# A change to a kernel

A Trainium2 kernel in Tile for eight cores. Each change is traced through the code before it is run; then its result is given, and at the end why.

## The inputs

From the reference program:

~~~python
kernel_name = 'mk_adj_preln_d2_adj_r2_4ad4a1'
~~~

The reference program's inputs, by name, type and shape, before any split over the cores:

~~~text
x: bfloat16 [16, 512, 384]
adj: bfloat16 [16, 512, 512]
L0_gnn_Wl: bfloat16 [2, 384, 384]
L0_gnn_bl: bfloat16 [2, 384]
L0_gnn_Ws: bfloat16 [2, 384, 384]
L0_gnn_bs: bfloat16 [2, 384]
L0_gnn_Wr: bfloat16 [2, 384, 384]
L0_gnn_br: bfloat16 [2, 384]
L0_gnn_ln_w: bfloat16 [2, 384]
L0_gnn_ln_b: bfloat16 [2, 384]
L1_gnn_W_left: bfloat16 [2, 384, 384]
L1_gnn_W_right: bfloat16 [2, 384, 384]
L1_gnn_W_lin: bfloat16 [2, 384, 384]
L1_gnn_b_lin: bfloat16 [2, 384]
L1_gnn_ln_a: bfloat16 [2, 384]
L1_gnn_ln_b: bfloat16 [2, 384]
~~~

## The kernel

This version passes the check below. Parts that the changes do not touch are left out, as marked.

~~~python
from contextlib import ExitStack
from concourse import mybir
import concourse.bass as bass
from concourse.libnrt import PhysicalAddress, get_dma_mask_from_physical, logical_to_physical_core_id
BF = mybir.dt.bfloat16
F32 = mybir.dt.float32
ALU = mybir.AluOpType
ACTF = mybir.ActivationFunctionType
AX = mybir.AxisListType
ENG = mybir.EngineType
P = 128
S = 512
D = 384
NT = S // P
NK = D // P
NB = 2
SCALE = float(D) ** -0.5
LAT = {
    ("V", "V"): 127, ("V", "A"): 128, ("V", "G"): 155, ("V", "P"): 150,
    ("A", "A"): 110, ("A", "V"): 152, ("A", "G"): 180, ("A", "P"): 174,
    ("G", "G"): 100, ("G", "V"): 70, ("G", "A"): 90, ("G", "P"): 100,
    ("S", "V"): 0, ("S", "A"): 0, ("S", "P"): 20, ("S", "G"): 20, ("S", "S"): 0,
    ("V", "S"): 100, ("A", "S"): 130, ("G", "S"): 70, ("P", "S"): 200,
    ("P", "P"): 3, ("P", "A"): 197, ("P", "V"): 196, ("P", "G"): 200,
# ... lines 25 to 31 stand in the diff
class Op:
    __slots__ = ("eng", "cost", "emit", "deps", "succ", "slots", "prio", "n", "fin", "bias", "tag", "tail", "key", "rt")
class Graph:
# ... lines 35 to 44 stand in the diff
        for x in w:
            deps.update(x.writers)
            deps.update(x.readers)
        deps.discard(o)
        for x in r:
            x.readers.append(o)
        for x in w:
# ... lines 52 to 59 stand in the diff
        self.ops.append(o)
        return o
    def schedule(self, caps, prio):
        for o in reversed(self.ops):
            m = 0.0
            for x in o.succ:
                v = LAT.get((o.eng, x.eng), 100) + x.prio
# ... lines 67 to 75 stand in the diff
                s.idx = None
        free = {c: [(0.0, i, None) for i in range(n)] for c, n in caps.items()}
        engfree = {}
        ready = {e: [] for e in "PVAGS"}
        for o in self.ops:
            if o.n == 0:
                o.rt = 0.0
                ready[o.eng].append(o)
# ... lines 84 to 91 stand in the diff
                best = None
                for o in ready[eng]:
                    t = o.rt
                    for s in o.slots:
                        if s.idx is None:
                            fl = free[s.cls]
                            if not fl:
                                t = None
                                break
                            f = fl[0]
                            v = f[0] + (LAT.get((f[2], eng), 100) if f[2] else 0.0)
# ... lines 103 to 106 left out
                    k = (t if t > ef else ef, o.key)
                    if best is None or k < best[0]:
                        best = (k, o)
                cand[eng] = best
            st, o = None, None
            for eng, c in cand.items():
                if c is not None and (st is None or c[0][0] < st):
                    st, o = c[0][0], c[1]
            assert o is not None, "no buffer left"
            touched = {o.eng}
            for s in o.slots:
                if s.idx is None:
                    s.idx = free[s.cls].pop(0)[1]
                    touched.update(USERS.get(s.cls, "PVAGS"))
            c = o.cost
            if o.eng == "P":
                if st - engfree.get("P", st) > 1300.0:
# ... lines 124 to 126 left out
            o.fin = st + c + o.tail
            engfree[o.eng] = st + c
            ready[o.eng].remove(o)
            order.append((st, len(order), o))
            for s in o.slots:
                s.left -= 1
                if s.left == 0:
                    last = max(s.ops, key=lambda z: z.fin)
                    free[s.cls].append((last.fin, s.idx, last.eng))
                    free[s.cls].sort(key=lambda z: z[0])
                    touched.update(USERS.get(s.cls, "PVAGS"))
            for x in o.succ:
                x.n -= 1
                if x.n == 0:
# ... lines 141 to 150 stand in the diff
 (1, 1): {'l': 'act', 'r': 'act', 's': 'pe'},
 (2, 0): 'act',
 (2, 1): 'act',
 (3, 0): 'act',
 (3, 1): 'pe'}
N0 = ['V', 'A']
# ... lines 157 to 165 stand in the diff
 (0, -1, 't'): 55337,
 (0, 0, 'c'): 47327,
 (0, 0, 'e'): 3127,
 (0, 0, 'l'): 36419,
 (0, 0, 'r'): 25211,
 (0, 0, 's'): 41537,
 (0, 0, 't'): 49562,
 (0, 0, 'u'): 69503,
 (0, 1, 'c'): -3175,
# ... lines 175 to 227 left out
def build(env):
# ... lines 229 to 231 left out
    def slot(cls, shape, dt):
        return Slot(cls, lambda i: e.tile(cls, i, shape, dt))
    def load(key, ns, r=()):
        x = Reg()
        g.op("S", ns, lambda: e.load(key), r=r, w=[x], tail=2000.0)
        return x
    R = {}
    X = [[load(("x", b, t), 379) for t in range(NT)] for b in range(NB)]
    for b in range(NB):
        R["adj", b] = load(("adj", b), 1560)
        R["adjT", b] = load(("adjT", b), 1900)
        for t in range(NT):
            parts = [load(("adjA", b, t, "u"), 379)] if t < NT - 1 else []
            parts += [load(("adjA", b, t, "d"), 379, r=[R["adjT", b]])] if t else []
            R["adjA", b, t] = parts
    for l in range(2):
        for nm in ("L0_gnn_Wl", "L0_gnn_Wr", "L0_gnn_Ws", "L1_gnn_W_lin"):
            R["wt", nm, l] = load(("wt", nm, l), 1290)
        for nm in ("L1_gnn_W_left", "L1_gnn_W_right"):
# ... lines 251 to 259 stand in the diff
    g.op("P", 5300, lambda: e.warm_pe(sw.tile), r=[ones], w=[Reg(sw)])
    g.op("G", 500, lambda: e.const_ident(), r=[ones], w=[ident])
    g.bias = "late1"
# ... lines 263 to 273 stand in the diff
    for b in range(NB):
        a, d = Reg(), Reg()
        g.op("V", 335, lambda b=b: e.make_adjR(b), r=[R["adj", b], masks], w=[a])
        g.op("V", 335, lambda b=b: e.make_adjD(b), r=[R["adjT", b], mge], w=[d])
        adjR.append(a)
        adjD.append(d)
    g.bias = None
    H = [{v: [Reg() for _ in range(NT)] for v in "lsr"} for _ in range(NB)]
# ... lines 282 to 288 stand in the diff
        def __getitem__(self, i):
            if self.t is None:
                self.t = e.tiny(self.n)
            return self.t[:, i] if isinstance(i, slice) else self.t[:, i:i + 1]
    def ln(b, ts, out_on, relu=False):
        n = len(ts)
        mv, r = Small(2 * n), Small(3 * n)
# ... lines 296 to 310 stand in the diff
                g.op("V", 290, lambda i=i, t=t, sn=sn: nc.vector.tensor_scalar(
                    out=sn.tile[:], in0=e.xs[b][:, t, :], scalar1=mv[2 * i], scalar2=r[n + i], op0=ALU.subtract, op1=ALU.mult),
                    r=[X[b][t], rr, rmvs[i]], w=[rn])
            else:
                rb = Reg()
                g.op("G", 233, lambda i=i: nc.gpsimd.tensor_scalar(out=r[2 * n + i], in0=mv[2 * i], scalar1=r[n + i], scalar2=-1.0,
                                                                 op0=ALU.mult, op1=ALU.mult), r=[rr, rmvs[i]], w=[rb])
                g.op("A", 600, lambda i=i, t=t, sn=sn: nc.scalar.activation(sn.tile[:], e.xs[b][:, t, :], ACTF.Relu if relu else ACTF.Identity,
# ... lines 319 to 324 stand in the diff
        def of(self, t):
            return [self.regs[t]] if self.by_tile else self.regs
    def transposes(b, l, ns, ci):
        part(b, l, "t")
        how = TR[b, l]
        sh = slot("hT", [P, NK, S], BF)
        cr = [] if ci is None else [cols]
        out = []
        def affine(dst, src, k):
            if ci is None:
                nc.scalar.activation(dst, src, ACTF.Relu)
            else:
                nc.scalar.activation(dst, src, ACTF.Relu, bias=e.cols[:, (ci + 1) * NK + k:(ci + 1) * NK + k + 1],
# ... lines 338 to 343 stand in the diff
                out.append(rh)
            if ci is None:
                return HT(sh, out, True)
            res = []
            for k in range(NK):
                rh = Reg(sh)
                g.op("A", 664, lambda k=k: affine(sh.tile[:, k, :], sh.tile[:, k, :], k), r=[*out, *cr], w=[rh])
                res.append(rh)
            return HT(sh, res, False)
# ... lines 353 to 358 stand in the diff
                    for k in range(NK):
                        nc.tensor.transpose(sp.tile[:, k, :], ns[it].slot.tile[:, k * P:(k + 1) * P], e.ident)
                g.op("P", 198, tr, r=[ident, ns[it]], w=[rp])
                d = lambda it=it: sh.tile[:, :, it * P:(it + 1) * P]
                if how[it] == "A":
                    g.op("A", 371, lambda sp=sp, d=d: nc.scalar.activation(d(), sp.tile[:], ACTF.Relu), r=[rp], w=[rh])
                else:
                    g.op("V", 265, lambda sp=sp, d=d: nc.vector.tensor_scalar(out=d(), in0=sp.tile[:], scalar1=0.0, scalar2=None, op0=ALU.max),
                         r=[rp], w=[rh])
# ... lines 368 to 373 stand in the diff
                for it in range(NT):
                    nc.tensor.transpose(sp.tile[:, it * P:(it + 1) * P], ns[it].slot.tile[:, k * P:(k + 1) * P], e.ident)
            g.op("P", 264, tr, r=[ident, *ns], w=[rp])
            g.op("A", 478 if ci is None else 664, lambda k=k, sp=sp: affine(sh.tile[:, k, :], sp.tile[:], k), r=[rp, *cr], w=[rh])
            out.append(rh)
        return HT(sh, out, False)
    def project(b, hT, wkey, bkey, l, v, how):
# ... lines 381 to 386 stand in the diff
            def mm(jt=jt, sp=sp):
                w = e.wt[wkey, l]
                for k in range(NK):
# ... lines 390 to 397 stand in the diff
                     r=[rp, br, ones_col], w=[dst])
            else:
# ... lines 400 to 413 stand in the diff
                                                              op0=ALU.subtract, op1=ALU.mult), r=[rsrc, rmean, R["b", wk]], w=[r1])
        g.op("V", 529, lambda: nc.vector.scalar_tensor_tensor(out=s1.tile[:], in0=s1.tile[:], scalar=r(), in1=e.bias[bk, 1],
                                                              op0=ALU.mult, op1=ALU.add), r=[rr, R["b", bk]], w=[r1])
        add_relu(b, t, s1, r1)
    def add_relu(b, t, s1, r1):
        rx = Reg()
        x = lambda: e.xs[b][:, t, :]
        g.op("V", 469, lambda: nc.vector.scalar_tensor_tensor(out=x(), in0=s1.tile[:], scalar=0.0, in1=x(), op0=ALU.max, op1=ALU.add),
             r=[r1, X[b][t]], w=[rx, X[b][t]])
        X[b][t] = rx
    def l0_layer(b, l, hT):
        last = l == 1
        sh, rh = hT.slot, hT.regs
        how = HOW[l, b]
# ... lines 428 to 433 stand in the diff
                for k in range(NK):
                    nc.tensor.matmul(su.tile[:], sh.tile[:, k, it * P:(it + 1) * P], sh.tile[:, k, :], start=(k == 0), stop=(k == NK - 1))
            g.op("P", 789, u, r=rh, w=[ru])
            m = Small(3)
            r0, r1, rz = Reg(), Reg(), Reg()
            g.op("V", 598, lambda m=m, su=su: nc.vector.tensor_reduce(m[0], su.tile[:], axis=AX.X, op=ALU.max, negate=True), r=[ru], w=[r0])
            g.op("V", 69, lambda m=m: nc.vector.tensor_scalar(out=m[1], in0=m[0], scalar1=SCALE, scalar2=None, op0=ALU.mult), r=[r0], w=[r1])
            sf = slot("F", [P, S], BF)
            rf = Reg(sf)
            g.op("A", 664, lambda m=m, su=su, sf=sf: nc.scalar.activation(sf.tile[:], su.tile[:], ACTF.Exp, scale=SCALE, bias=m[1], accum_out=m[2]),
# ... lines 444 to 460 stand in the diff
                g.op("S", 1200, lambda it=it, sp=sp: nc.sync.dma_start_transpose(out=sp.tile[:], in_=Pn[it].slot.tile[:]), r=[Pn[it]], w=[rp],
                     tail=1450.0)
            else:
                st_ = slot("mm", [P, NT, P], BF)
                rt = Reg(st_)
                def pt(it=it, st_=st_):
                    for jt in range(NT):
                        nc.tensor.transpose(st_.tile[:, jt, :], Pn[it].slot.tile[:, jt * P:(jt + 1) * P], e.ident)
                g.op("P", 264, pt, r=[Pn[it], ident], w=[rt])
                if PT[b, l] == "pe":
                    g.op("A", 478, lambda st_=st_, sp=sp: nc.scalar.activation(sp.tile[:], st_.tile[:], ACTF.Copy), r=[rt], w=[rp])
                else:
                    g.op("V", 335, lambda st_=st_, sp=sp: nc.vector.tensor_copy(sp.tile[:], st_.tile[:]), r=[rt], w=[rp])
            g.op("V", 269, lambda it=it, sp=sp, spd=spd: nc.vector.tensor_tensor(
                out=spd.tile[:, 0:3, :], in0=sp.tile[:, it, :].unsqueeze(1).broadcast_to([P, 3, P]), in1=e.masks[:], op=ALU.mult),
                r=[rp, masks], w=[rd])
            sc = slot("mm", [P, 512], F32)
            rc = Reg(sc)
            def ctx(it=it, sp=sp, spd=spd, sc=sc):
                hl, hs, hr = e.H[b]["l"], e.H[b]["s"], e.H[b]["r"]
                todo = [(sp.tile[:, jt, :], (hl if jt > it else hr)[:, jt, 0:D + 1]) for jt in range(NT) if jt != it]
                todo += [(spd.tile[:, 0, :], hl[:, it, 0:D + 1]), (spd.tile[:, 2, :], hr[:, it, 0:D + 1]), (spd.tile[:, 1, :], hs[:, it, 0:D + 1])]
                for q, (lh, rh_) in enumerate(todo):
                    nc.tensor.matmul(sc.tile[:, 0:D + 1], lh, rh_, start=(q == 0), stop=(q == len(todo) - 1))
            g.op("P", 1182, ctx, r=[rp, rd, Hl[it], Hs[it], Hr[it], *Hl[it + 1:], *Hr[:it]], w=[rc])
            m, rz = Z[it]
            q, st, mv = Small(5), Small(6), Small(2)
            rq0, rq1, rst, rmv, rv, rr, rb = Reg(), Reg(), Reg(), Reg(), Reg(), Reg(), Reg()
            g.op("V", 65, lambda m=m, q=q, sc=sc: nc.vector.scalar_tensor_tensor(
                out=q[0], in0=m[2], scalar=1e-10, in1=sc.tile[:, D:D + 1], op0=ALU.mult, op1=ALU.add), r=[rc, rz], w=[rq0])
            g.op("G", 233, lambda q=q: nc.gpsimd.tensor_scalar(out=q[1], in0=q[0], scalar1=q[0], scalar2=1e-12, op0=ALU.mult, op1=ALU.mult),
                 r=[rq0], w=[rq1])
            g.op("V", 469, lambda st=st, sc=sc: nc.vector.bn_stats(st[0:6], sc.tile[:, 0:D]), r=[rc], w=[rst])
# ... lines 494 to 502 stand in the diff
                sn = slot("n", [P, D], BF)
                rn = Reg(sn)
                g.op("A", 558, lambda q=q, sc=sc, sn=sn: nc.scalar.activation(sn.tile[:], sc.tile[:, 0:D], ACTF.Identity, bias=q[4], scale=q[3]),
# ... lines 506 to 515 stand in the diff
        last = l == 1
        sh, rh = hT.slot, hT.regs
        pT = []
        part(b, 2 + l, "p")
        for nm in ("L1_gnn_W_left", "L1_gnn_W_right"):
# ... lines 521 to 526 stand in the diff
                    w = e.wn[nm, l]
                    for o in range(NK):
                        nc.tensor.matmul(sp.tile[:], w[:, o, hh * P:(hh + 1) * P], sh.tile[:, o, :], start=(o == 0), stop=(o == NK - 1))
                g.op("P", 789, proj, r=[*rh, R["wn", nm, l]], w=[rp])
                if EV[b, 2 + l][hh + NK * (nm == "L1_gnn_W_right")] == "A":
                    g.op("A", 478, lambda hh=hh, so=so, sp=sp: nc.scalar.activation(so.tile[:, hh, :], sp.tile[:], ACTF.Copy), r=[rp], w=[rt])
                else:
                    g.op("V", 602, lambda hh=hh, so=so, sp=sp: nc.vector.tensor_copy(so.tile[:, hh, :], sp.tile[:]), r=[rp], w=[rt])
                ro.append(rt)
            pT.append((so, ro))
        (sl, rl), (sr, rr_) = pT
        part(b, 2 + l, "l")
        project(b, hT, "L1_gnn_W_lin", "L1_gnn_b_lin", l, "l", HOW[2 + l, b])
        part(b, 2 + l, "b")
        sub, sv = slot("mm", [P, NT, P], F32), slot("Vb", [P, NT, P], F32)
        rub, rvb = Reg(sub), Reg(sv)
        def ub():
            for it in range(NT):
                isl = slice(it * P, (it + 1) * P)
                for k in range(NK):
                    nc.tensor.matmul(sub.tile[:, it, :], sh.tile[:, k, isl], sr.tile[:, k, isl], start=(it == 0 and k == 0),
                                     stop=(k == NK - 1), skip_group_check=True)
        g.op("P", 792, ub, r=[*rh, *rr_], w=[rub])
        g.op("V", 602, lambda: nc.vector.tensor_tensor(out=sv.tile[:], in0=sub.tile[:], in1=e.adjR[b][:], op=ALU.mult), r=[rub, adjR[b]], w=[rvb])
        outs = []
# ... lines 552 to 557 stand in the diff
                first = True
                for jt in range(NT):
                    src = sl if jt >= it else sr
                    for k in range(NK):
                        nc.tensor.matmul(su.tile[:, jt, :], sh.tile[:, k, jt * P:(jt + 1) * P], src.tile[:, k, isl], start=first,
                                         stop=(k == NK - 1), skip_group_check=True)
                        first = False
            g.op("P", 792, u, r=[*rh, *rl] + (rr_ if it else []), w=[ru])
            g.op("V", 602, lambda isl=isl, su=su, sV=sV: nc.vector.tensor_tensor(out=sV.tile[:], in0=su.tile[:], in1=e.adjA[b][:, :, isl], op=ALU.mult),
                 r=[ru, adjD[b], *adjA[b]], w=[rV])
# ... lines 568 to 578 stand in the diff
                    nc.tensor.matmul(sc.tile[:, 0:D + 1], sP.tile[:, jt, :], hx[:, jt, 0:D + 1], start=(jt == 0), stop=(jt == NT - 1))
# ... lines 580 to 588 stand in the diff
                g.op("A", 464, lambda q=q, sc=sc, sz=sz: nc.scalar.activation(sz.tile[:], sc.tile[:, 0:D], ACTF.Copy, scale=q[1]), r=[rc, r1], w=[rz])
            else:
                g.op("V", 469, lambda q=q, sc=sc, sz=sz: nc.vector.tensor_scalar(out=sz.tile[:], in0=sc.tile[:, 0:D], scalar1=q[1], scalar2=None,
                                                                                 op0=ALU.mult), r=[rc, r1], w=[rz])
# ... lines 593 to 604 stand in the diff
                 r=[rd, rmv], w=[rb])
            sn = slot("n", [P, D], BF)
            rn = Reg(sn)
            g.op("A", 600, lambda q=q, sz=sz, sn=sn: nc.scalar.activation(sn.tile[:], sz.tile[:], ACTF.Identity, bias=q[5], scale=q[4]),
# ... lines 609 to 615 stand in the diff
        return None if last else transposes(b, 2 + l, outs, 2)
    def done(b, it):
        g.op("G", 700, lambda: e.send(b, it), r=[X[b][it]]).tag = "send"
    for b in range(NB):
        part(b, -1, "n")
        dma = TR[b, -1] == "dma"
        ns = [x for ts in ((0, 1), (2, 3)) for x in ln(b, ts, "A" if dma else N0[b], relu=dma)]
        hT = transposes(b, -1, ns, None)
        for l in range(2):
            hT = l0_layer(b, l, hT)
        for l in range(2):
            hT = l1_layer(b, l, hT, done)
# ... lines 628 to 630 left out
def kernel(tc, ins, outs):
    nc = tc.nc
    out = outs[0]
    with ExitStack() as es:
        const = es.enter_context(tc.tile_pool(name="const", bufs=1))
        work = es.enter_context(tc.tile_pool(name="work", bufs=1))
        psum = es.enter_context(tc.tile_pool(name="psum", bufs=1, space=bass.MemoryType.PSUM))
        e = Env()
        e.nc = nc
        def ctile(shape, dt, name):
            return const.tile(shape, dt, name=name)
        e.xs = [ctile([P, NT, D], BF, f"x{b}") for b in range(NB)]
        e.adj = [ctile([P, NT, S], BF, f"adj{b}") for b in range(NB)]
        e.adjT = [ctile([P, NT, S], BF, f"adjT{b}") for b in range(NB)]
# ... lines 645 to 658 stand in the diff
        def tiny(n):
            t = tinies[:, used[0]:used[0] + n]
            used[0] += n
            assert used[0] <= 700
            return t
        e.tiny = tiny
        def new_tile(cls, i, shape, dt):
            pool = psum if cls == "mm" else work
            return pool.tile(shape, dt, tag=f"{cls}{i}", name=f"{cls}{i}")
        e.tile = new_tile
        cols_src = ("L0_gnn_ln_w", "L0_gnn_ln_b", "L1_gnn_ln_a", "L1_gnn_ln_b")
        def do_load(key):
            kind = key[0]
            dma = nc.sync.dma_start
            if kind == "x":
                _, b, t = key
                dma(out=e.xs[b][:, t, :], in_=ins["x"][b, t * P:(t + 1) * P, :])
            elif kind == "adj":
                dma(out=e.adj[key[1]][:], in_=ins["adj"][key[1]].rearrange("(t p) j -> p t j", p=P))
            elif kind == "adjT":
                nc.sync.dma_start_transpose(out=e.adjT[key[1]][:], in_=ins["adj"][key[1]])
            elif kind == "adjA":
                _, b, t, half = key
                if half == "u":
                    dma(out=e.adjA[b][:, t, (t + 1) * P:], in_=ins["adj"][b, t * P:(t + 1) * P, (t + 1) * P:])
                else:
                    dma(out=e.adjA[b][:, t, 0:t * P], in_=e.adjT[b][:, t, 0:t * P])
            elif kind == "wt":
                t = ctile([P, NK, D], BF, f"wt_{key[1]}{key[2]}")
                nc.sync.dma_start_transpose(out=t[:], in_=ins[key[1]][key[2]])
                e.wt[key[1], key[2]] = t
            elif kind == "wn":
                t = ctile([P, NK, D], BF, f"wn_{key[1]}{key[2]}")
                dma(out=t[:], in_=ins[key[1]][key[2]].rearrange("(t p) d -> p t d", p=P))
                e.wn[key[1], key[2]] = t
            elif kind == "b":
                t = ctile([P, 2, D], BF, f"b_{key[1]}")
                dma(out=t[:], in_=ins[key[1]].rearrange("l d -> (l d)").partition_broadcast(P))
                for l in range(2):
                    e.bias[key[1], l] = t[:, l, :]
            elif kind == "rows":
                i = key[1]
                dma(out=rows[i * NK:(i + 1) * NK, :], in_=ins[cols_src[i]][0].rearrange("(k p) -> k p", p=P))
        e.load = do_load
        def mask(o, op, base, cm, st):
            nc.gpsimd.affine_select(out=o, in_=e.ones[:], pattern=[[st, P]], compare_op=op, fill=0.0, base=base, channel_multiplier=cm)
# ... lines 705 to 710 stand in the diff
            mask(e.masks[:, 2, :], ALU.is_ge, -1, -1, 1)
            mask(mge[:], ALU.is_ge, 0, 1, -1)
        def const_ones_col():
# ... lines 714 to 729 stand in the diff
                                                        in1=mge[:].unsqueeze(1).broadcast_to([P, NT, P]), op=ALU.mult)
        every = {(b, t): ctile([P, 7, D], BF, f"every{b}{t}") for b in range(NB) for t in range(NT)}
        sent = []
        cc = []
        def send(b, t):
            if not cc:
                cc.append(es.enter_context(tc.collective(replica_groups=[list(range(8))], shared_outs=[x[:] for x in every.values()],
                                                         sems=NB * NT + 1)))
            sem = cc[0].sems[len(sent)]
            ev = every[b, t]
            sent.append((b, t))
            for arm in tc.SwitchCoreId([ENG.Pool], n=128):
# ... lines 742 to 744 left out
                if me:
                    pa = PhysicalAddress.from_phys(phys[0], node_id=arm.node_id_4)
                    mask = get_dma_mask_from_physical(phys[me], phys[0])
                    cc[0].remote_dma(ev[:, me - 1, :], e.xs[b][:, t, :], remote_sem=sem, pid=pa.pnc, routing_id=pa.rid,
                                     dma_engine_mask=mask, local_sem=cc[0].sems[-1])
                    if len(sent) == NB * NT:
                        cc[0].wait_inc(cc[0].sems[-1], NB * NT * bin(mask).count("1"), acquire_for_writing=[x[:] for x in e.xs],
# ... lines 752 to 771 left out
~~~

## The check

Each version is built for the chip and then run in the instruction-level simulator with its race detector on. The run must end, and the outputs must be finite and agree with the reference within bounds. A version can fail by a data race, a semaphore race, a deadlock, NaN or inf, wrong values, a read of memory that it has not written, or a refusal by the build. The simulator fills memory that was never written with NaN and refuses most reads of bytes that still belong to an earlier tile. Tile gives a tile its slot at its first write; tiles of one tag take their slots in the order in which the code first writes them, while other ready work may be reordered; a deadlock over slots is found when the kernel is built.

## Change 1, to the kernel above

~~~diff
--- before.py
+++ after.py
@@ -25,7 +25,7 @@
 }
 class Slot:
     def __init__(self, cls, make):
-        self.cls, self.make, self.ops, self.left, self.idx, self.tile = cls, make, set(), 0, None, None
+        self.cls, self.make, self.ops, self.left, self.idx, self.tile = cls, make, {}, 0, None, None
 class Reg:
     def __init__(self, slot=None):
         self.slot, self.writers, self.readers = slot, [], []
@@ -35,10 +35,12 @@
     def __init__(self):
         self.ops = []
         self.bias = None
+        self.sub = 0
         self.tag = None
     def op(self, eng, cost, emit, r=(), w=(), tail=0.0):
         o = Op()
-        o.eng, o.cost, o.emit, o.succ, o.slots, o.tail, o.bias, o.tag = eng, cost, emit, [], set(), tail, self.bias, self.tag
+        o.eng, o.cost, o.emit, o.succ, o.slots, o.tail, o.tag = eng, cost, emit, [], {}, tail, self.tag
+        o.bias = (*self.bias, self.sub) if isinstance(self.bias, tuple) else self.bias
         deps = set()
         for x in r:
             deps.update(x.writers)
@@ -52,8 +54,8 @@
             x.writers.append(o)
         for x in (*r, *w):
             if x.slot is not None:
-                x.slot.ops.add(o)
-                o.slots.add(x.slot)
+                x.slot.ops[o] = None
+                o.slots[x.slot] = None
         o.deps = deps
         for d in deps:
             d.succ.append(o)
@@ -67,9 +69,9 @@
                 if v > m:
                     m = v
             o.prio = o.cost + o.tail + m
-        for o in self.ops:
+        for i, o in enumerate(self.ops):
             o.n = len(o.deps)
-            o.key = -(o.prio + prio.get(o.bias, 0.0))
+            o.key = -(o.prio + (prio[i] if isinstance(prio, list) else prio.get(o.bias, 0.0)))
             o.fin = 0.0
             for s in o.slots:
                 s.left = len(s.ops)
@@ -84,8 +86,8 @@
         order = []
         cold = 0.0
         count = len(self.ops)
-        cand = {}
-        dirty = set("PVAGS")
+        cand = dict.fromkeys("PVAGS")
+        dirty = "PVAGS"
         while len(order) < count:
             for eng in dirty:
                 ef = engfree.get(eng, 0.0)
@@ -141,10 +143,10 @@
                     x.rt = max(d.fin + LAT.get((d.eng, x.eng), 100) for d in x.deps)
                     ready[x.eng].append(x)
                     touched.add(x.eng)
-            dirty = touched
+            dirty = sorted(touched)
         return order
-USERS = {"mm": "P", "F": "A", "Pn": "V", "PT": "AVS", "V": "V", "Vb": "V", "z": "AV", "t1": "V", "t2": "V", "n": "AV", "hT": "AVS", "pT": "AV"}
-CAPS = {"mm": 8, "F": 3, "Pn": 9, "PT": 5, "V": 2, "Vb": 2, "z": 3, "t1": 4, "t2": 3, "n": 9, "hT": 3, "pT": 4}
+USERS = {"mm": "P", "F": "A", "Pn": "VG", "PT": "AVS", "V": "V", "Vb": "V", "z": "AV", "t1": "VG", "t2": "V", "bx": "G", "n": "AV", "hT": "AVS", "pT": "AV"}
+CAPS = {"mm": 8, "F": 3, "Pn": 9, "PT": 5, "V": 2, "Vb": 2, "z": 3, "t1": 4, "t2": 3, "bx": 5, "n": 9, "hT": 3, "pT": 4}
 HOW = {(0, 0): {'l': 'dve', 'r': 'dve', 's': 'act'},
  (0, 1): {'l': 'dve', 'r': 'dve', 's': 'dve'},
  (1, 0): {'l': 'act', 'r': 'dve', 's': 'dve'},
@@ -157,9 +159,11 @@
 N2 = ['A', 'V']
 TR = {(0, -1): 'VVVV', (0, 0): 'dma', (0, 1): 'AAAV', (0, 2): 'pe', (1, -1): 'AAAA', (1, 0): 'pe', (1, 1): 'AAAA', (1, 2): 'pe'}
 PT = {(0, 0): 'dma', (0, 1): 'dma', (1, 0): 'dma', (1, 1): 'pe'}
-RES = {(0, 1): 'ssns', (0, 3): 'ssns', (1, 1): 'ssns', (1, 3): 'nsnn'}
+RES = {(b, l): 'MMNS' for b in range(2) for l in (1, 3)}
 EV = {(0, 2): 'AAAAAV', (0, 3): 'AAAAVA', (1, 2): 'AVVVVA', (1, 3): 'VAAAAA'}
 ZE = {(0, 2): 'AVAV', (0, 3): 'AAAA', (1, 2): 'AAVA', (1, 3): 'AAAA'}
+PM = {(b, l): 'VVVV' for b in range(2) for l in range(4)}
+SM = {(b, l): 'abcv' for b in range(2) for l in (2, 3)}
 PRIO = {'late1': -6340,
  'late2': -119686,
  (0, -1, 'n'): 94134,
@@ -251,9 +255,11 @@
             R["wn", nm, l] = load(("wn", nm, l), 900)
     for nm in ("L0_gnn_bl", "L0_gnn_bs", "L0_gnn_br", "L0_gnn_ln_w", "L0_gnn_ln_b", "L1_gnn_b_lin", "L1_gnn_ln_a", "L1_gnn_ln_b"):
         R["b", nm] = load(("b", nm), 590)
+    zrows = Reg()
+    g.op("V", 75, lambda: e.zero_rows(), w=[zrows])
     for i in range(4):
-        R["rows", i] = load(("rows", i), 379)
-    ident, masks, mge, ones = Reg(), Reg(), Reg(), Reg()
+        R["rows", i] = load(("rows", i), 379, r=[zrows])
+    ident, masks, mge, ones, row0 = Reg(), Reg(), Reg(), Reg(), Reg()
     g.op("V", 141, lambda: e.const_ones(), w=[ones])
     g.op("A", 1400, lambda: e.warm(), r=[ones])
     sw = slot("mm", [P, P], F32)
@@ -263,11 +269,12 @@
     g.op("G", 800, lambda: e.const_masks(), r=[ones], w=[masks, mge])
     ones_col = Reg()
     g.op("G", 250, lambda: e.const_ones_col(), w=[ones_col])
+    g.op("G", 250, lambda: e.const_row0(), r=[ones], w=[row0])
     cols = Reg()
-    sc = slot("mm", [P, 4 * NK], BF)
+    sc = slot("mm", [P, P], BF)
     rc = Reg(sc)
-    g.op("P", 30, lambda: e.cols_t(sc.tile), r=[ident] + [R["rows", i] for i in range(4)], w=[rc])
-    g.op("V", 77, lambda: nc.vector.tensor_copy(e.cols[:], sc.tile[:]), r=[rc], w=[cols])
+    g.op("P", 66, lambda: e.cols_t(sc.tile), r=[ident, zrows] + [R["rows", i] for i in range(4)], w=[rc])
+    g.op("V", 77, lambda: nc.vector.tensor_copy(e.cols[:], sc.tile[:, 0:4 * NK]), r=[rc], w=[cols])
     adjR, adjD = [], []
     adjA = [[x for t in range(NT) for x in R["adjA", b, t]] for b in range(NB)]
     g.bias = "late2"
@@ -282,7 +289,7 @@
     def tiny(n):
         return e.tiny(n)
     def part(*key):
-        g.bias = key
+        g.bias, g.sub = key, 0
     class Small:
         def __init__(self, n):
             self.n, self.t = n, None
@@ -296,15 +303,17 @@
         ra, rr = Reg(), Reg()
         rmvs = []
         for i, t in enumerate(ts):
+            g.sub = t
             st = Small(6)
             rst, rmv = Reg(), Reg()
             g.op("V", 469, lambda st=st, t=t: nc.vector.bn_stats(st[0:6], e.xs[b][:, t, :]), r=[X[b][t]], w=[rst])
             g.op("V", 75, lambda st=st, i=i: nc.vector.bn_aggr(mv[2 * i:2 * i + 2], st[0:6]), r=[rst], w=[rmv])
             rmvs.append(rmv)
         g.op("V", 69, lambda: nc.vector.tensor_scalar(out=r[0:n], in0=mv[1:2 * n:2], scalar1=1e-5, scalar2=None, op0=ALU.add), r=rmvs, w=[ra])
-        g.op("G", 505, lambda: nc.gpsimd.tensor_tensor(out=r[n:2 * n], in0=r[0:n], in1=e.phalf[:, 0, 0:n], op=ALU.pow), r=[ra], w=[rr])
+        g.op("G", 346 + 159 * n, lambda: nc.gpsimd.tensor_tensor(out=r[n:2 * n], in0=r[0:n], in1=e.phalf[:, 0, 0:n], op=ALU.pow), r=[ra], w=[rr])
         outs = []
         for i, t in enumerate(ts):
+            g.sub = t
             sn = slot("n", [P, D], BF)
             rn = Reg(sn)
             if out_on == "V":
@@ -319,6 +328,11 @@
                                                                           bias=r[2 * n + i], scale=r[n + i]), r=[X[b][t], rr, rb], w=[rn])
             outs.append(rn)
         return outs
+    def times(eng, out, a, b, r, w):
+        if eng == "V":
+            g.op("V", 335, lambda: nc.vector.tensor_tensor(out=out(), in0=a(), in1=b(), op=ALU.mult), r=r, w=w)
+        else:
+            g.op("G", 1107, lambda: nc.gpsimd.tensor_tensor(out=out(), in0=a(), in1=b(), op=ALU.mult), r=r, w=w)
     class HT:
         def __init__(self, sh, regs, by_tile):
             self.slot, self.regs, self.by_tile = sh, regs, by_tile
@@ -338,6 +352,7 @@
                                      scale=e.cols[:, ci * NK + k:ci * NK + k + 1])
         if how == "dma":
             for it in range(NT):
+                g.sub = it
                 rh = Reg(sh)
                 g.op("S", 1150, lambda it=it: nc.sync.dma_start_transpose(out=sh.tile[:, :, it * P:(it + 1) * P], in_=ns[it].slot.tile[:]),
                      r=[ns[it]], w=[rh], tail=1350.0)
@@ -353,6 +368,7 @@
         if how != "pe":
             assert ci is None
             for it in range(NT):
+                g.sub = it
                 sp = slot("mm", [P, NK, P], BF)
                 rp, rh = Reg(sp), Reg(sh)
                 def tr(it=it, sp=sp):
@@ -368,6 +384,7 @@
                 out.append(rh)
             return HT(sh, out, True)
         for k in range(NK):
+            g.sub = k
             sp = slot("mm", [P, S], BF)
             rp, rh = Reg(sp), Reg(sh)
             def tr(k=k, sp=sp):
@@ -381,6 +398,7 @@
         sh = hT.slot
         wr, br = R["wt", wkey, l], R["b", bkey]
         for jt in range(NT):
+            g.sub = jt
             sp = slot("mm", [P, 512], F32)
             rp = Reg(sp)
             dst = H[b][v][jt]
@@ -390,8 +408,8 @@
                     nc.tensor.matmul(sp.tile[:, 0:D], sh.tile[:, k, jt * P:(jt + 1) * P], w[:, k, :], start=(k == 0),
                                      stop=(k == NK - 1 and how != "pe"))
                 if how == "pe":
-                    nc.tensor.matmul(sp.tile[:, 0:D], e.ones[0:1, :], e.bias[bkey, l][0:1, :], start=False, stop=True)
-            g.op("P", 591 + (197 if how == "pe" else 0), mm, r=[*hT.of(jt), wr] + ([br, ones] if how == "pe" else []), w=[rp])
+                    nc.tensor.matmul(sp.tile[:, 0:D], e.row0, e.bias[bkey, l], start=False, stop=True)
+            g.op("P", 591 + (197 if how == "pe" else 0), mm, r=[*hT.of(jt), wr] + ([br, row0] if how == "pe" else []), w=[rp])
             d = lambda jt=jt: e.H[b][v][:, jt, 0:D]
             if how == "dve":
                 g.op("V", 469, lambda d=d, sp=sp: nc.vector.tensor_tensor(out=d(), in0=sp.tile[:, 0:D], in1=e.bias[bkey, l], op=ALU.add),
@@ -400,14 +418,49 @@
                 g.op("A", 413, lambda d=d, sp=sp: nc.scalar.activation(d(), sp.tile[:, 0:D], ACTF.Copy), r=[rp, ones_col], w=[dst])
                 if how == "act":
                     g.op("G", 866, lambda d=d: nc.gpsimd.tensor_tensor(out=d(), in0=d(), in1=e.bias[bkey, l], op=ALU.add), r=[br], w=[dst])
-    def residual(b, t, rn, wk, bk):
+    def early(b, l, it):
+        return RES[b, l][it] if RES[b, l][it] in "NSM" else None
+    def shifted(b, t, bk):
+        sb = slot("bx", [P, D], BF)
+        rb = Reg(sb)
+        old = g.bias, g.sub
+        part(b, 0 if bk[1] == "0" else 2, "x")
+        g.sub = t
+        g.op("G", 866, lambda: nc.gpsimd.tensor_tensor(out=sb.tile[:], in0=e.xs[b][:, t, :], in1=e.bias[bk, 1], op=ALU.add),
+             r=[X[b][t], R["b", bk]], w=[rb])
+        g.bias, g.sub = old
+        return sb, rb
+    def add_max(b, t, s1, r1):
+        rx = Reg()
+        x = lambda: e.xs[b][:, t, :]
+        g.op("V", 269, lambda: nc.vector.tensor_tensor(out=x(), in0=s1.tile[:], in1=x(), op=ALU.max), r=[r1, X[b][t]], w=[rx, X[b][t]])
+        X[b][t] = rx
+    def residual(b, t, rn, wk, bk, early):
         s1 = slot("t1", [P, D], BF)
+        if early:
+            sb, rb = shifted(b, t, bk)
+            r1, sn = Reg(s1), rn.slot
+            eng, ns_, v = ("G", 866, nc and nc.gpsimd) if early == "M" else ("V", 269, nc and nc.vector)
+            g.op(eng, ns_, lambda: v.tensor_tensor(out=s1.tile[:], in0=sn.tile[:], in1=e.bias[wk, 1], op=ALU.mult), r=[rn, R["b", wk]], w=[r1])
+            g.op("V", 269, lambda: nc.vector.tensor_tensor(out=s1.tile[:], in0=s1.tile[:], in1=sb.tile[:], op=ALU.add), r=[rb], w=[r1])
+            add_max(b, t, s1, r1)
+            return
         r1 = Reg(s1)
         sn = rn.slot
         g.op("V", 269, lambda: nc.vector.tensor_tensor(out=s1.tile[:], in0=sn.tile[:], in1=e.bias[wk, 1], op=ALU.mult), r=[rn, R["b", wk]], w=[r1])
         g.op("V", 269, lambda: nc.vector.tensor_tensor(out=s1.tile[:], in0=s1.tile[:], in1=e.bias[bk, 1], op=ALU.add), r=[R["b", bk]], w=[r1])
         add_relu(b, t, s1, r1)
-    def residual2(b, t, src, rsrc, mean, rmean, r, rr, wk, bk):
+    def residual2(b, t, src, rsrc, mean, rmean, r, rr, wk, bk, early):
+        if early:
+            sb, rb = shifted(b, t, bk)
+            s1, s2 = slot("t2", [P, D], F32), slot("t1", [P, D], BF)
+            r1, r2 = Reg(s1), Reg(s2)
+            g.op("V", 469, lambda: nc.vector.scalar_tensor_tensor(out=s1.tile[:], in0=src(), scalar=mean(), in1=e.bias[wk, 1],
+                                                                  op0=ALU.subtract, op1=ALU.mult), r=[rsrc, rmean, R["b", wk]], w=[r1])
+            g.op("V", 529, lambda: nc.vector.scalar_tensor_tensor(out=s2.tile[:], in0=s1.tile[:], scalar=r(), in1=sb.tile[:],
+                                                                  op0=ALU.mult, op1=ALU.add), r=[r1, rr, rb], w=[r2])
+            add_max(b, t, s2, r2)
+            return
         s1 = slot("t2", [P, D], F32)
         r1 = Reg(s1)
         g.op("V", 469, lambda: nc.vector.scalar_tensor_tensor(out=s1.tile[:], in0=src(), scalar=mean(), in1=e.bias[wk, 1],
@@ -428,6 +481,7 @@
         Pn, Z = [], []
         part(b, l, "u")
         for it in range(NT):
+            g.sub = it
             su = slot("mm", [P, S], F32)
             ru = Reg(su)
             def u(it=it, su=su):
@@ -444,17 +498,17 @@
                  r=[ru, r1], w=[rf, rz])
             sp = slot("Pn", [P, S], BF)
             rp = Reg(sp)
-            g.op("V", 335, lambda it=it, sf=sf, sp=sp: nc.vector.tensor_tensor(out=sp.tile[:], in0=sf.tile[:], in1=e.adj[b][:, it, :], op=ALU.mult),
-                 r=[rf, R["adj", b]], w=[rp])
+            times(PM[b, l][it], lambda sp=sp: sp.tile[:], lambda sf=sf: sf.tile[:], lambda it=it: e.adj[b][:, it, :], [rf, R["adj", b]], [rp])
             Pn.append(rp)
             Z.append((m, rz))
         for v, nm in (("s", "Ws"), ("r", "Wr"), ("l", "Wl")):
             part(b, l, v)
             project(b, hT, "L0_gnn_" + nm, "L0_gnn_b" + v, l, v, how[v])
         Hl, Hs, Hr = H[b]["l"], H[b]["s"], H[b]["r"]
-        part(b, l, "c")
         outs = []
         for it in range(NT):
+            part(b, l, "c")
+            g.sub = it
             sp, spd = slot("PT", [P, NT, P], BF), slot("PT", [P, NT, P], BF)
             rp, rd = Reg(sp), Reg(spd)
             if PT[b, l] == "dma":
@@ -494,9 +548,10 @@
             g.op("V", 75, lambda st=st, mv=mv: nc.vector.bn_aggr(mv[0:2], st[0:6]), r=[rst], w=[rmv])
             g.op("V", 69, lambda q=q, mv=mv: nc.vector.tensor_tensor(out=q[2], in0=q[1], in1=mv[1], op=ALU.add), r=[rmv, rq1], w=[rv])
             g.op("G", 505, lambda q=q: nc.gpsimd.tensor_tensor(out=q[3], in0=q[2], in1=e.phalf[:, 0, 0:1], op=ALU.pow), r=[rv], w=[rr])
-            if last and RES[b, l][it] == "s":
+            if last and RES[b, l][it] in "sS":
                 part(b, l, "e")
-                residual2(b, it, lambda sc=sc: sc.tile[:, 0:D], rc, lambda mv=mv: mv[0], rmv, lambda q=q: q[3], rr, "L0_gnn_ln_w", "L0_gnn_ln_b")
+                g.sub = it
+                residual2(b, it, lambda sc=sc: sc.tile[:, 0:D], rc, lambda mv=mv: mv[0], rmv, lambda q=q: q[3], rr, "L0_gnn_ln_w", "L0_gnn_ln_b", early(b, l, it))
             else:
                 g.op("G", 233, lambda q=q, mv=mv: nc.gpsimd.tensor_scalar(out=q[4], in0=mv[0], scalar1=q[3], scalar2=-1.0, op0=ALU.mult, op1=ALU.mult),
                      r=[rr, rmv], w=[rb])
@@ -506,10 +561,10 @@
                      r=[rc, rr, rb], w=[rn])
                 if last:
                     part(b, l, "e")
-                    residual(b, it, rn, "L0_gnn_ln_w", "L0_gnn_ln_b")
+                    g.sub = it
+                    residual(b, it, rn, "L0_gnn_ln_w", "L0_gnn_ln_b", early(b, l, it))
             if last:
                 [rn] = ln(b, [it], "A" if TR[b, l] == "dma" else N2[b], relu=TR[b, l] == "dma")
-                part(b, l, "c")
             outs.append(rn)
         return transposes(b, l, outs, None if last else 0)
     def l1_layer(b, l, hT, done):
@@ -521,6 +576,7 @@
             so = slot("pT", [P, NK, S], BF)
             ro = []
             for hh in range(NK):
+                g.sub = hh + NK * (nm == "L1_gnn_W_right")
                 sp = slot("mm", [P, S], F32)
                 rp, rt = Reg(sp), Reg(so)
                 def proj(nm=nm, hh=hh, sp=sp):
@@ -552,6 +608,7 @@
         for it in range(NT):
             isl = slice(it * P, (it + 1) * P)
             part(b, 2 + l, "u")
+            g.sub = it
             su, sV, sE, sP = slot("mm", [P, NT, P], F32), slot("V", [P, NT, P], F32), slot("F", [P, NT, P], BF), slot("Pn", [P, NT, P], BF)
             ru, rV, rE, rP = Reg(su), Reg(sV), Reg(sE), Reg(sP)
             def u(it=it, isl=isl, su=su):
@@ -568,11 +625,11 @@
             g.op("V", 202, lambda it=it, sV=sV: nc.vector.tensor_tensor(out=sV.tile[:, it, :], in0=sV.tile[:, it, :], in1=sv.tile[:, it, :], op=ALU.add),
                  r=[rvb], w=[rV])
             g.op("A", 520, lambda sV=sV, sE=sE: nc.scalar.activation(sE.tile[:], sV.tile[:], ACTF.Exp, scale=SCALE), r=[rV], w=[rE])
-            g.op("V", 335, lambda isl=isl, sE=sE, sP=sP: nc.vector.tensor_tensor(out=sP.tile[:], in0=sE.tile[:], in1=e.adjT[b][:, :, isl], op=ALU.mult),
-                 r=[rE, R["adjT", b]], w=[rP])
+            times(PM[b, 2 + l][it], lambda sP=sP: sP.tile[:], lambda sE=sE: sE.tile[:], lambda isl=isl: e.adjT[b][:, :, isl], [rE, R["adjT", b]], [rP])
             sc = slot("mm", [P, 512], F32)
             rc = Reg(sc)
             part(b, 2 + l, "c")
+            g.sub = it
             def ctx(sP=sP, sc=sc):
                 hx = e.H[b]["l"]
                 for jt in range(NT):
@@ -580,9 +637,15 @@
             g.op("P", 788, ctx, r=[rP, *H[b]["l"]], w=[rc])
             q, st, mv = Small(7), Small(6), Small(2)
             r0, r1, rz, rst, rmv, rs, rt, rd, rb = (Reg() for _ in range(9))
-            g.op("V", 67, lambda q=q, sc=sc: nc.vector.tensor_scalar(out=q[0], in0=sc.tile[:, D:D + 1], scalar1=1e-10, scalar2=None, op0=ALU.add),
-                 r=[rc], w=[r0])
-            g.op("V", 75, lambda q=q: nc.vector.reciprocal(q[1], q[0]), r=[r0], w=[r1])
+            small = SM[b, 2 + l][it]
+            if small in "ab":
+                g.op("V", 67, lambda q=q, sc=sc: nc.vector.tensor_scalar(out=q[0], in0=sc.tile[:, D:D + 1], scalar1=1e-10, scalar2=None, op0=ALU.add),
+                     r=[rc], w=[r0])
+                g.op("G", 505, lambda q=q: nc.gpsimd.tensor_tensor(out=q[1], in0=q[0], in1=e.phalf[:, 2, 0:1], op=ALU.pow), r=[r0], w=[r1])
+            else:
+                g.op("V", 67, lambda q=q, sc=sc: nc.vector.tensor_scalar(out=q[0], in0=sc.tile[:, D:D + 1], scalar1=1e-10, scalar2=None, op0=ALU.add),
+                     r=[rc], w=[r0])
+                g.op("V", 75, lambda q=q: nc.vector.reciprocal(q[1], q[0]), r=[r0], w=[r1])
             sz = slot("z", [P, D], F32)
             rz.slot = sz
             if ZE[b, 2 + l][it] == "A":
@@ -593,12 +656,18 @@
             g.op("V", 465, lambda st=st, sz=sz: nc.vector.bn_stats(st[0:6], sz.tile[:]), r=[rz], w=[rst])
             g.op("V", 75, lambda st=st, mv=mv: nc.vector.bn_aggr(mv[0:2], st[0:6]), r=[rst], w=[rmv])
             g.op("G", 505, lambda q=q, mv=mv: nc.gpsimd.tensor_tensor(out=q[2], in0=mv[1], in1=e.phalf[:, 1, 0:1], op=ALU.pow), r=[rmv], w=[rs])
-            g.op("V", 69, lambda q=q: nc.vector.tensor_scalar(out=q[3], in0=q[2], scalar1=(float(D) / (D - 1)) ** 0.5, scalar2=1e-3,
-                                                              op0=ALU.mult, op1=ALU.add), r=[rs], w=[rt])
-            g.op("V", 75, lambda q=q: nc.vector.reciprocal(q[4], q[3]), r=[rt], w=[rd])
-            if last and RES[b, 2 + l][it] == "s":
+            if small in "bc":
+                g.op("G", 233, lambda q=q: nc.gpsimd.tensor_scalar(out=q[3], in0=q[2], scalar1=(float(D) / (D - 1)) ** 0.5, scalar2=1e-3,
+                                                                 op0=ALU.mult, op1=ALU.add), r=[rs], w=[rt])
+                g.op("G", 505, lambda q=q: nc.gpsimd.tensor_tensor(out=q[4], in0=q[3], in1=e.phalf[:, 2, 0:1], op=ALU.pow), r=[rt], w=[rd])
+            else:
+                g.op("V", 69, lambda q=q: nc.vector.tensor_scalar(out=q[3], in0=q[2], scalar1=(float(D) / (D - 1)) ** 0.5, scalar2=1e-3,
+                                                                  op0=ALU.mult, op1=ALU.add), r=[rs], w=[rt])
+                g.op("V", 75, lambda q=q: nc.vector.reciprocal(q[4], q[3]), r=[rt], w=[rd])
+            if last and RES[b, 2 + l][it] in "sS":
                 part(b, 2 + l, "e")
-                residual2(b, it, lambda sz=sz: sz.tile[:], rz, lambda mv=mv: mv[0], rmv, lambda q=q: q[4], rd, "L1_gnn_ln_a", "L1_gnn_ln_b")
+                g.sub = it
+                residual2(b, it, lambda sz=sz: sz.tile[:], rz, lambda mv=mv: mv[0], rmv, lambda q=q: q[4], rd, "L1_gnn_ln_a", "L1_gnn_ln_b", early(b, 2 + l, it))
                 done(b, it)
                 continue
             g.op("V", 130, lambda q=q, mv=mv: nc.vector.tensor_scalar(out=q[5], in0=mv[0], scalar1=q[4], scalar2=-1.0, op0=ALU.mult, op1=ALU.mult),
@@ -609,7 +678,8 @@
                  r=[rz, rd, rb], w=[rn])
             if last:
                 part(b, 2 + l, "e")
-                residual(b, it, rn, "L1_gnn_ln_a", "L1_gnn_ln_b")
+                g.sub = it
+                residual(b, it, rn, "L1_gnn_ln_a", "L1_gnn_ln_b", early(b, 2 + l, it))
                 done(b, it)
             else:
                 outs.append(rn)
@@ -645,14 +715,14 @@
         e.adjA = [ctile([P, NT, S], BF, f"adjA{b}") for b in range(NB)]
         e.adjR = [ctile([P, NT, P], BF, f"adjR{b}") for b in range(NB)]
         e.H = [{v: ctile([P, NT, D + 2], BF, f"H{v}{b}") for v in "lsr"} for b in range(NB)]
-        rows = ctile([4 * NK, P], BF, "rows")
+        rows = ctile([P, P], BF, "rows")
         e.cols = ctile([P, 4 * NK], F32, "cols")
         e.ones = ctile([P, P], BF, "ones")
         warm = ctile([P, 1], F32, "warm")
         e.masks = ctile([P, 3, P], BF, "masks")
         e.ident = e.masks[:, 1, :]
         mge = ctile([P, P], BF, "mge")
-        e.phalf = ctile([P, 2, NT], F32, "phalf")
+        e.phalf = ctile([P, 3, NT], F32, "phalf")
         tinies = ctile([P, 700], F32, "tinies")
         e.wt, e.wn, e.bias = {}, {}, {}
         used = [0]
@@ -705,6 +775,7 @@
         def const_ident():
             nc.gpsimd.memset(e.phalf[:, 0, :], -0.5)
             nc.gpsimd.memset(e.phalf[:, 1, :], 0.5)
+            nc.gpsimd.memset(e.phalf[:, 2, :], -1.0)
             mask(e.ident, ALU.is_equal, 0, 1, -1)
         def const_masks():
             mask(e.masks[:, 0, :], ALU.is_ge, -1, 1, -1)
@@ -714,16 +785,20 @@
             for b in range(NB):
                 for v in "lsr":
                     nc.gpsimd.memset(e.H[b][v][:, :, D:D + 2], 1.0)
+        row0 = ctile([P, P], BF, "row0")
+        e.row0 = row0[:]
+        e.const_row0 = lambda: mask(row0[:], ALU.is_ge, 0, -1, 0)
         def diag(t):
             return t[:].rearrange("p t (q i) -> p (t q) i", i=P)[:, ::NT + 1, :]
         e.const_ones = lambda: nc.vector.memset(e.ones[:], 1.0)
+        e.zero_rows = lambda: nc.vector.memset(rows[:], 0.0)
         e.warm = lambda: nc.scalar.activation(warm[:], e.ones[:, 0:1], ACTF.Exp)
         def warm_pe(t):
             for _ in range(55):
                 nc.tensor.matmul(t[:], e.ones[:], e.ones[:], start=True, stop=True)
         e.warm_pe = warm_pe
         e.const_ident, e.const_masks, e.const_ones_col = const_ident, const_masks, const_ones_col
-        e.cols_t = lambda t: nc.tensor.transpose(t[:], rows[:], e.ident[0:4 * NK, 0:4 * NK])
+        e.cols_t = lambda t: nc.tensor.transpose(t[:], rows[:], e.ident)
         e.make_adjR = lambda b: nc.vector.tensor_tensor(out=e.adjR[b][:], in0=diag(e.adj[b]), in1=e.masks[:, 2:3, :].broadcast_to([P, NT, P]),
                                                         op=ALU.mult)
         e.make_adjD = lambda b: nc.vector.tensor_tensor(out=diag(e.adjA[b]), in0=diag(e.adjT[b]),
~~~

### Trace

1. Hunks in order.
- `Slot.ops` and `Op.slots` become dicts. `Graph.sub` is added, and a tuple `bias` gets `sub` as a fourth entry.
- `schedule` may take a list for `prio`. `cand` is pre-filled and `dirty` is sorted.
- `USERS`/`CAPS` get `bx` (5 slots), and `G` joins `Pn` and `t1`.
- `RES` becomes `'MMNS'` throughout. `PM` is all `V` and `SM` is `'abcv'`.
- `zero_rows` precedes the row loads. `rows` grows to [128,128], and `cols_t` transposes the full square.
- `row0` replaces the one-partition `e.ones[0:1, :]` bias matmul.
- `times`, `early`, `shifted` and `add_max` are new, with early branches in `residual` and `residual2`.
- The reciprocals of L1 may become GpSimd `pow`. `phalf` gets a third row of -1.0.

2. Containers. `for s in o.slots`, `max(s.ops, key=...)` and `len(s.ops)` all work over dict keys. Neither class as printed defines equality, so hashing is by identity. `cand` holding None is covered by `if c is not None`. This gives a fixed iteration order and touches no memory.

3. Bias keys. `PRIO` keys are `(0, 0, 'c')`, three entries. `o.bias` is now `(0, 0, 'c', it)`. `prio.get(o.bias, 0.0)` therefore misses, unless the unseen caller passes a list or a dict with other keys. Only `late1` and `late2`, plain strings, still match. So the emitted order probably changes. Does that alter results? Each op is appended only when `x.n == 0`, so the order stays topological over `Reg` edges.

4. Two things depend on order beyond those edges. First, `phalf`: the `pow` ops list `r=[ra]`, `[rv]`, `[r0]`, `[rmv]` or `[rt]`, not `ident`. The first LN `pow` needs an x load (tail 2000), two `bn_stats` and two `bn_aggr`, so it starts past 3000. `const_ident` is ready near 141+155 on an idle G. Its rivals before 2000 are `ones_col` 250, `row0` 250 and masks 800, with `ident` itself 500: 1800 in all. G picks the earliest start, so the memsets, the new `phalf[:, 2, :]` included, are emitted before every `pow`.

5. Second, slot exhaustion, `assert o is not None, "no buffer left"`. Take `bx`: eight `shifted` ops of L0 become ready after loads, and five get slots. An `M` or `N` tile takes `t1` at its multiply and then waits for `rb`. At most three L0 tiles lack `bx`, so they hold at most three of the four `t1`. A tile with `bx` can therefore still run. When (0,0) finishes, `shifted` for L1 on (0,0) competes with the waiting L0 one. The latter was ready earlier and has the longer path, so its key wins. `bx` alone does not lock.

6. `PT` has five slots and each L0 tile uses two (`sp`, then `spd`). Could five `sp` be taken before any `spd`? On the DMA path S spends 1200 per `sp`. With starts at 0, 1200 and 2400, the first transpose is done at 2650, and the fifth `sp` would start at 4800 at the earliest. V therefore has about 2150 to place one `spd`; after one pair is complete, `ctx` frees two. P carries about 4·789 + 12·591 = 10248 per layer and batch against roughly 7.8 µs of V work, so V probably has gaps. A lock needs V backlogged with longer-path work throughout. This cannot be excluded on the page, but is not shown. Once ordered, a tag's new tile follows all ops of the old one (`s.left == 0`), so emission itself adds no slot cycle.

7. Rows. `zero_rows` memsets all of [128,128] on V, and each load has `r=[zrows]` and overwrites 3 partitions: 0–2, 3–5, 6–8, 9–11. The transpose reads 128 partitions, all written. The PSUM output is [128,128] bf16, the input dtype, 256 bytes in one bank, and the copy takes columns 0–11. The previous 12-row product gives the same numbers.

8. `row0`: `mask(row0[:], ALU.is_ge, 0, -1, 0)` tests 0 − p + 0·j ≥ 0, true only for p = 0, so row 0 is ones and the rest zeros. With `e.bias[bkey, l]` broadcast over all partitions, the K=128 matmul adds exactly the bias. `r` lists `row0` and `br`, so both are written first, and it stays inside the group with `start=False`.

9. Residual algebra. The old form is relu(n·w + b) + x. The new one is max(n·w + (x + b), x), which is equal. In `residual`, the multiply goes to `s1`, then `sb` is added with `r=[rb]`, `w=[r1]`, then the max. In `residual2`, (src − mean)·w stays F32 in `t2`, then ·r + sb into bf16 `t1`. The extra roundings are bf16 steps at the size of x, like that of the stored output.

10. Does `shifted` read the right x? It reads `X[b][t]` as of graph building: the load for L0, `rx` for L1. `add_max` writes that same `X[b][t]`, so `deps.update(x.readers)` puts it after the GpSimd read. For `bk[1]`, "L0_..." gives "0" and "L1_..." gives "1", which affects only the bias key. `shifted` restores `g.bias, g.sub`. The closures are per call, so `sb`, `v`, `s1` do not leak.

11. Engine legality. `M` multiplies SBUF `n` with SBUF bias on GpSimd, and `shifted` also reads only SBUF. The PSUM source `sc` is read by V. `v` is `nc and nc.gpsimd`, harmless if `nc` is None in a dry build. GpSimd has no PSUM operand, as the Trainium skill's PSUM page demands.

12. `SM`. For `a` and `b`, q[0] = z + 1e-10 > 0 and the power -1 gives the reciprocal. For `b` and `c`, q[3] = std·c + 1e-3 > 0, then power -1. All small operands are F32 in `tinies` or `phalf`, and counts stay 7, 6, 2, so `used[0] <= 700` is untouched. Consecutive GpSimd ops stay on their own partitions, and Tile places the waits.

13. Space, with tiles rounded to 32 bytes. Const: x 6144, adj/adjT/adjA 24576, adjR 2048, H 18624, rows 256, cols 64, ones 256, warm 32, masks 768, mge 256, phalf 64, tinies 2816, wt 18432, wn 9216, bias 12288, every 43008, row0 256, total 139104. Work: F 3072, Pn 9216, PT 5120, V 4096, Vb 4096, z 4608, t1 3072, t2 4608, bx 3840, n 6912, hT 9216, pT 12288, total 70144. Sum 209248. The Trainium skill's SBUF page leaves about 208 KiB after the descriptor scratch, so about 3,600 bytes remain. PSUM still has eight one-bank tags.

14. `USERS` completeness. `bx` is first taken only by G, `t1` by V or G, and `Pn` by V (G if `PM` said so). Stale candidates would need a missing engine, and none is missing.

15. Weighing. Values, dependencies, legality and space close. The remaining exposure is the reordered list schedule hitting "no buffer left" on `PT` or another class, possible but not shown. The riskiest new access is the GpSimd read of `e.xs[b][:, t, :]` in `shifted` against the in-place max, closed by `w=[rx, X[b][t]]`. The forecast is a pass.

Verdict before the run: it passes the check (chance of passing: 76 in 100).

### Result

The version passed the check.

## Why change 1 passed

A near version was refused by the build:

~~~text
ValueError: I-1611 (InstTensorScalarPtr): ins[0], tensor 'mm1_1594', is in PSUM, which the Pool engine (nc.gpsimd) cannot read or write, and the compiler refuses it. Issue this instruction on nc.vector or nc.scalar, or give it a tensor in SBUF
~~~

From that version to this one:

~~~diff
--- before.py
+++ after.py
@@ -311,5 +311,5 @@
             rmvs.append(rmv)
         g.op("V", 69, lambda: nc.vector.tensor_scalar(out=r[0:n], in0=mv[1:2 * n:2], scalar1=1e-5, scalar2=None, op0=ALU.add), r=rmvs, w=[ra])
-        g.op("G", 505, lambda: nc.gpsimd.tensor_tensor(out=r[n:2 * n], in0=r[0:n], in1=e.phalf[:, 0, 0:n], op=ALU.pow), r=[ra], w=[rr])
+        g.op("G", 346 + 159 * n, lambda: nc.gpsimd.tensor_tensor(out=r[n:2 * n], in0=r[0:n], in1=e.phalf[:, 0, 0:n], op=ALU.pow), r=[ra], w=[rr])
         outs = []
         for i, t in enumerate(ts):
@@ -333,5 +333,5 @@
             g.op("V", 335, lambda: nc.vector.tensor_tensor(out=out(), in0=a(), in1=b(), op=ALU.mult), r=r, w=w)
         else:
-            g.op("G", 1140, lambda: nc.gpsimd.tensor_tensor(out=out(), in0=a(), in1=b(), op=ALU.mult), r=r, w=w)
+            g.op("G", 1107, lambda: nc.gpsimd.tensor_tensor(out=out(), in0=a(), in1=b(), op=ALU.mult), r=r, w=w)
     class HT:
         def __init__(self, sh, regs, by_tile):
@@ -640,5 +640,5 @@
             small = SM[b, 2 + l][it]
             if small in "ab":
-                g.op("G", 233, lambda q=q, sc=sc: nc.gpsimd.tensor_scalar(out=q[0], in0=sc.tile[:, D:D + 1], scalar1=1e-10, scalar2=None, op0=ALU.add),
+                g.op("V", 67, lambda q=q, sc=sc: nc.vector.tensor_scalar(out=q[0], in0=sc.tile[:, D:D + 1], scalar1=1e-10, scalar2=None, op0=ALU.add),
                      r=[rc], w=[r0])
                 g.op("G", 505, lambda q=q: nc.gpsimd.tensor_tensor(out=q[1], in0=q[0], in1=e.phalf[:, 2, 0:1], op=ALU.pow), r=[r0], w=[r1])
~~~

The place where the near version broke is the new branch `if small in "ab":`. `SM` is `'abcv'`, so in every batch and L1 layer tiles 0 and 1 take it. The branch moves a reciprocal to GpSimd as a power of -1.0. Its input, however, starts as `sc.tile[:, D:D + 1]`, and `sc` is `slot("mm", [P, 512], F32)`, a PSUM tile.

The line that keeps it right is `g.op("V", 67, ... nc.vector.tensor_scalar(out=q[0], in0=sc.tile[:, D:D + 1], ...`. VectorE takes the sum out of PSUM into `q[0]`. Only then does `nc.gpsimd.tensor_tensor(out=q[1], in0=q[0], in1=e.phalf[:, 2, 0:1], op=ALU.pow)` run, on SBUF operands, with `phalf[:, 2, :]` set to -1.0 by `const_ident`.

The near version issued that first instruction as `nc.gpsimd.tensor_scalar` on the same `sc.tile`. The build refused I-1611, an `InstTensorScalarPtr` whose `ins[0]`, `mm1_1594`, is in PSUM. Among the differing lines only this one moves a PSUM read; the other two alter cost figures.

The deciding rule stands in the message, and the Trainium skill's PSUM page says the same: GpSimd cannot touch PSUM. The simulator's pass settles nothing about the chip; no chip run is shown.

The trace in hindsight. Step 11 decided it: "GpSimd has no PSUM operand". It named `sc` as read by V but did not quote the `q[0]` line. Step 12 treated that line for values only, and its "All small operands are F32 in `tinies` or `phalf`" is false for that line's `in0=sc.tile[:, D:D + 1]`, which lies in PSUM. Step 15 ranked `shifted` as riskiest, so the near fault's place was covered only in general.

Step 6 is false in "per layer and batch against roughly 7.8 µs of V work". Four tiles at 598 + 69 + 335 make 4008. Two 'dve' projections add 3752, giving 7760 for `HOW` (0, 0) and (1, 0). For (0, 1), with three, it is 9636; for (1, 1), with none, 4008. The step's 10248 for P is also too low for (1, 1): its 'pe' projection adds 4·197 = 788, which makes 11036.

Step 13's total recounts to 209248. Steps 3 and 6 left the list schedule partly open, with the `prio` caller unprinted; the passed build settles that no buffer ran out.

To carry over. When a change moves small per-tile arithmetic to GpSimd, check each moved instruction's input for a PSUM tile, and keep the first read out of PSUM on VectorE or ScalarE.
